# A change to a kernel

A Trainium2 kernel in Tile for eight cores. Each change is traced through the code before it is run; then its result is given, and at the end why.

## The inputs

From the reference program:

~~~python
kernel_name = 'mk_seq_postln_d2_jaxref_r8_9d0209'
~~~

The reference program's inputs, by name, type and shape, before any split over the cores:

~~~text
L0_attn_input: bfloat16 [8, 512, 128]
L0_attn_qkv: bfloat16 [128, 3, 16, 64]
L0_attn_q_bias: bfloat16 [16, 64]
L0_attn_positional: bfloat16 [32, 16, 64]
L0_attn_out_kernel: bfloat16 [1024, 128]
L0_attn_out_bias: bfloat16 [128]
L0_ffn_Wg: bfloat16 [128, 8]
L0_ffn_bg: bfloat16 [8]
L0_ffn_W1: bfloat16 [8, 128, 256]
L0_ffn_b1: bfloat16 [8, 256]
L0_ffn_W2: bfloat16 [8, 256, 128]
L0_ffn_b2: bfloat16 [8, 128]
L1_attn_wq: bfloat16 [128, 128]
L1_attn_bq: bfloat16 [128]
L1_attn_wk: bfloat16 [128, 128]
L1_attn_bk: bfloat16 [128]
L1_attn_wv: bfloat16 [128, 128]
L1_attn_bv: bfloat16 [128]
L1_attn_wo: bfloat16 [128, 128]
L1_attn_bo: bfloat16 [128]
L1_attn_wfq: bfloat16 [128, 128]
L1_attn_bfq: bfloat16 [128]
L1_attn_wfg: bfloat16 [128, 128]
L1_attn_bfg: bfloat16 [128]
L1_attn_up: bfloat16 [16, 1, 8]
L1_attn_uz: bfloat16 [16, 1, 8]
L1_ffn_gate_w: bfloat16 [128, 8]
L1_ffn_w1: bfloat16 [8, 128, 512]
L1_ffn_w2: bfloat16 [8, 512, 128]
~~~

## The kernel

This version passes the check below. Parts that the changes do not touch are left out, as marked.

~~~python
import ml_dtypes
import numpy as np
from concourse import bass, mybir
F32 = mybir.dt.float32
BF = mybir.dt.bfloat16
AF = mybir.ActivationFunctionType
ALU = mybir.AluOpType
AX = mybir.AxisListType
S_W = (3.0 * 128 * 16 * 64) ** (-0.25)
S_O = S_W * (1024 * 128) ** (-0.25)
EPS = 1e-5
CORES = ("core_a", "core_b", "hbm")
def input_shard_spec():
    return {"L0_attn_input": (CORES, None, None)}
def _const_tables():
    s, f = 512, 16
    i = np.arange(f, dtype=np.float64)
    w = 1250.0 ** (-(2 * i) / 32.0)
    t = np.arange(s, dtype=np.float64)
    ang = w[:, None] * t[None, :]
    sn, cs = np.sin(ang), np.cos(ang)
    amp = np.sqrt(2.0) * 32.0 ** (-0.5) / S_W
# ... lines 23 to 53 left out
def kernel(tc, ins, outs, stage=None):
    nc = tc.nc
    out = outs[0]
    V, A, G, T, SP = nc.vector, nc.scalar, nc.gpsimd, nc.tensor, nc.sync
    MAN = {mybir.EngineType.PE, mybir.EngineType.Activation, mybir.EngineType.DVE}
# ... lines 59 to 66 left out
    zero_d = nc.inline_tensor(np.zeros((128, 512), ml_dtypes.bfloat16), name="zeros")
    lt_d = nc.inline_tensor(np.array([[-1.0 if r < c else 0.0 for r in range(8)] for c in range(8)], np.float32), name="lt")
    cst = tc.sbuf_pool(name="cst", bufs=1)
    with cst as C, tc.sbuf_pool(name="wk", bufs=2) as W, tc.psum_pool(name="ps", bufs=2) as PS:
        made = {}
        def ct(shape, dt, name):
            if name not in made:
                made[name] = C.tile(shape, dt, name=name, tag=name)
            return made[name]
        def misc(shape, dt=F32):
            return PS.tile(shape, dt, name="m", tag="m", bufs=4)
# ... lines 78 to 99 left out
        def kt_fill(p0, p1, eng):
            for two in range(2):
                lo = 64 * (1 - two)
                eng.dma_start(out=kk4[lo:lo + 64, p0:p1, two, :], in_=kt_d[:, :].unsqueeze(1).to_broadcast([64, p1 - p0, 512]))
# ... lines 104 to 156 left out
        def late_loads(after):
            for dst in (kkz[0:1, 0, 0:1], f1[0:1, 0, 0:1], f2[0:1, 0, 0, 0:1]):
                G.tensor_copy(dst, after)
            SP.dma_start(out=kkz[:], in_=zero_d[:, :].unsqueeze(1).to_broadcast([128, 16, 512]))
            SP.dma_start(out=f1[:], in_=ins["L1_ffn_w1"][:, :, :].rearrange("e d f -> d e f"))
            SP.dma_start(out=f2[:], in_=ins["L1_ffn_w2"][:, :, :].rearrange("e (f u) d -> f e u d", u=4))
        def tb(name, rows=128):
            o, n = off[name]
            return tabs[0:rows, o:o + n]
# ... lines 166 to 189 left out
        def wq_transposes(hf):
            ps = misc([128, 4, 128], BF)
            for p in range(4):
                T.transpose(ps[:, p, :], wq[:, (4 * hf + p) * 128:(4 * hf + p + 1) * 128], ident)
            V.tensor_copy(wqT[:, 4 * hf:4 * hf + 4, :], ps[:])
        def wq_copies(hf):
            for two, a in ((0, 0), (1, 3)):
                d, x = wqr[:, 4 * hf:4 * hf + 4, a, :], wq3[:, 4 * hf:4 * hf + 4, two, :]
                if hf:
                    G.tensor_copy(d, x)
                else:
                    A.activation(d, x, AF.Copy)
        def wq_fold(p0, p1):
            ps = misc([128, p1 - p0, 128])
            for p in range(p0, p1):
                T.matmul(ps[:, p - p0, :], lhsT=wqT[:, p, :], rhs=ppbd[:, p, :], start=True, stop=True)
            V.tensor_copy(wqr[:, p0:p1, 1:3, :].rearrange("x p a h -> x p (a h)"), ps[:])
        def start():
            wm = misc([128, 128])
            def warm0(n):
                for _ in range(n):
                    T.matmul(wm[:], lhsT=onesb[:, 0:128], rhs=onesb[:, 0:128], start=True, stop=True)
# ... lines 212 to 230 left out
        def start_bias():
            ps = misc([128, 8])
            for p in range(8):
                T.matmul(ps[64:128, p:p + 1], lhsT=ppbd[:, p, 0:64], rhs=vcb[:, p:p + 1], start=True, stop=True)
                T.matmul(ps[0:64, p:p + 1], lhsT=ppbd[:, p, 64:128], rhs=vcb[:, p:p + 1], start=True, stop=True)
            V.tensor_scalar(bqr[64:128, :, 0], ps[64:128, :], 1.0 / S_W, None, ALU.mult)
            V.tensor_scalar(bqr[0:64, :, 1], ps[0:64, :], 1.0 / S_W, None, ALU.mult)
            V.tensor_scalar(bqr[0:64, :, 0], vcb[0:64, :], 1.0 / S_W, None, ALU.mult)
            V.tensor_scalar(bqr[64:128, :, 1], vcb[64:128, :], 1.0 / S_W, None, ALU.mult)
# ... lines 240 to 243 left out
        def vproj(half, j):
            ps = misc([128, 512])
            T.matmul(ps[:], lhsT=xT[:, j * 128:(j + 1) * 128], rhs=wv[:, half * 512:(half + 1) * 512], start=True, stop=True)
            A.activation(vx[j][:, half * 8:half * 8 + 8, 0:64], ps[:].rearrange("t (n h) -> t n h", h=64), AF.Copy)
        def qproj(n, h, mid=None):
            p, two, c = n // 2, n % 2, slice(256 * h, 256 * h + 256)
            ps = misc([128, 256])
            T.matmul(ps[:], lhsT=wqr[:, p, 2 * two:2 * two + 2, :].rearrange("x a h -> x (a h)"), rhs=xT[:, c], start=True, stop=True)
            if mid:
                mid()
            V.scalar_tensor_tensor(qr[:, n, c], ps[:], bqr[:, p, two:two + 1], tqs[two][:, c], ALU.add, ALU.mult)
        def kproj(p):
# ... lines 256 to 262 left out
            ks = W.tile([128, 512], BF, name="ks", tag="ks", bufs=2)
            A.activation(ks[:, lo:512], ps[:], AF.Copy)
            G.tensor_copy(kk[64:128, 2 * p + 1, :], ks[64:128, :])
            lo = 256 if p == 0 else 0
            V.tensor_copy(kk[0:64, 2 * p, lo:512], ks[0:64, lo:512])
        def score(dst, n, j, q0, q1):
            T.matmul(dst, lhsT=kk[:, n, j * 128:(j + 1) * 128], rhs=qr[:, n, q0:q1], start=True, stop=True)
        def causal(ap_list, pattern):
            G.affine_select(ap_list, ap_list, pattern=pattern, compare_op=ALU.is_ge, fill=0.0, base=0, channel_multiplier=-1)
        SC = S_W / 8.0
        units = [(0, n) for n in range(16)] + [(2, n) for n in range(16)] + [(3, n) for n in range(16)]
        def s0(u, P0):
            i, n = u
            s = P0.tile([128, 512], F32, name="S0", tag="S0", bufs=2)
            if i == 0:
                score(s[:, 0:256], n, 0, 0, 256)
                score(s[:, 256:384], n, 1, 128, 256)
            else:
                for j in range(i + 1):
                    score(s[:, j * 128:(j + 1) * 128], n, j, i * 128, (i + 1) * 128)
            return s
        def exp0(u, s):
            i, n = u
            w = 512 if i == 3 else 384
            pt = W.tile([128, 512], BF, name=("pta", "", "ptb", "ptc")[i], tag="pt", bufs=6)
            A.activation(pt[:, 0:w], s[:, 0:w], AF.Exp, scale=SC)
            if i == 0:
                causal(pt[:, 0:384].rearrange("k (c b) -> k c b", b=128)[:, 0:3:2, :], [[0, 2], [1, 128]])
            else:
                causal(pt[:, i * 128:(i + 1) * 128], [[1, 128]])
            return pt
        def pv0(u, pt, st, P0):
            i, n = u
            if i == 0:
                if n % 2 == 0:
                    st["o"] = P0.tile([128, 2, 2, 65], F32, name="o0", tag="o0", bufs=2)
# ... lines 299 to 306 left out
            else:
                if n % 4 == 0:
                    st["o"] = P0.tile([128, 4, 65], F32, name="o0", tag="o0", bufs=2)
# ... lines 310 to 312 left out
                if n % 4 == 3:
                    V.reciprocal(rl[:, i, n - 3:n + 1], o[:, :, 64])
                    V.tensor_tensor(osb[:, i, n - 3:n + 1, :], o[:, :, 0:64],
                                    rl[:, i, n - 3:n + 1].unsqueeze(2).to_broadcast([128, 4, 64]), ALU.mult)
        bg = []
        def advance():
            for g in list(bg):
                if next(g, "end") == "end":
                    bg.remove(g)
        def unsafe(rs, shape):
            b0 = ct(shape, F32, "x2o_2")
            b1_ = ct(shape, F32, "x2o_3")
            bad = ct([128, 1], F32, "uns2")
            badb = ct([128, 1], BF, "uns3")
            V.tensor_scalar(b0[:], rs, 1e-25, None, ALU.is_lt)
            V.scalar_tensor_tensor(b1_[:], rs, 1e20, b0[:], ALU.is_gt, ALU.add, accum_out=bad[:])
            V.tensor_copy(badb[:], bad[:])
            return badb
        def rows(s, scale, vs, d, dst):
            mx = W.tile([128, 1], F32, name="mx", tag="mx", bufs=2)
            V.tensor_reduce(mx[:], s, AX.X, ALU.max)
            V.tensor_scalar(mx[:], mx[:], -scale, None, ALU.mult)
            pr = W.tile([128, 512], BF, name="pr", tag="pt", bufs=6)
# ... lines 336 to 339 left out
            pt = W.tile([128, 4, 128], BF, name="prT", tag="pt", bufs=6)
# ... lines 341 to 344 left out
            lr = W.tile([128, 1], F32, name="lr", tag="lr", bufs=2)
            V.reciprocal(lr[:], o[:, d:d + 1])
            V.tensor_scalar(dst, o[:, 0:d], lr[:], None, ALU.mult)
        K = {}
# ... lines 349 to 384 left out
            G.memset(bvo[:], 0.0)
            one1 = onesb[0:1, 0:1]
            ps = misc([1, 2, 128])
            T.matmul(ps[:, 0, :], lhsT=vb[:, 0:1], rhs=w1s["wfq"][:], start=True, stop=False)
            T.matmul(ps[:, 0, :], lhsT=vb[:, 0:1], rhs=w1s["wfg"][:], start=False, stop=False)
            T.matmul(ps[:, 0, :], lhsT=one1, rhs=r1["bfq"][:], start=False, stop=False)
            T.matmul(ps[:, 0, :], lhsT=one1, rhs=r1["bfg"][:], start=False, stop=True)
            T.matmul(ps[:, 1, :], lhsT=vb[:, 2:3], rhs=w1s["wo"][:], start=True, stop=False)
            T.matmul(ps[:, 1, :], lhsT=one1, rhs=r1["bo"][:], start=False, stop=True)
            V.tensor_copy(bc_row[:], ps[:, 0, :])
            V.tensor_copy(bvo[0:1, :], ps[:, 1, :])
            yield
            upz = ct([128, 2, 16], BF, "upz")
            up1 = ct([128, 2, 16], BF, "up1")
            for k in range(2):
                G.tensor_scalar(upz[:, k, :], tb("m16"), vcol[:, 11 + k:12 + k], -2.0, ALU.mult, ALU.mult)
                G.tensor_scalar(up1[:, k, :], tb("m16"), vcol[:, 11 + k:12 + k], None, ALU.mult)
            yield
            bqk = ct([128, 8], F32, "bqk")
            ps = misc([128, 8])
            for k in range(2):
                for a in range(4):
                    T.matmul(ps[:, 4 * k + a:4 * k + a + 1], lhsT=bpad[:, k, a, :, :].rearrange("o g r -> o (g r)"), rhs=one1, start=True, stop=True)
            V.tensor_scalar(bqk[:, 0:4], ps[:, 0:4], 8.0 ** -0.5, None, ALU.mult)
            V.tensor_copy(bqk[:, 4:8], ps[:, 4:8])
            yield
            G.tensor_scalar(wqp[:, :, :, 0:8], w1s["wq"][:].rearrange("x (a g d) -> x a g d", a=4, g=4), 8.0 ** -0.5, None, ALU.mult)
            G.tensor_copy(wkp[:, :, :, 0:8], w1s["wk"][:].rearrange("x (a g d) -> x a g d", a=4, g=4))
            kcb = ct([128, 4, 512], BF, "kcb")
            K.update(kcb=kcb, bgB=bgB, wqp=wqp, wkp=wkp, cf=cf, xb=xb, b1T=b1T, wc=wc, wgl=wgl,
                     bc_row=bc_row, bvo=bvo, upz=upz, up1=up1, bqk=bqk)
            for _ in range(6):
                yield
            for a in range(4):
                V.tensor_scalar(kcb[:, a, :], tb("kc"), bqk[:, 4 + a:5 + a], None, ALU.add)
                yield
        def stats(pre, mv):
            st = W.tile([128, 6], F32, name="st", tag="st", bufs=4)
            V.bn_stats(st[:], pre)
            V.bn_aggr(mv, st[:])
        def rstd(rs, var):
            A.activation(rs, var, AF.Ln, bias=epsc[:])
            A.activation(rs, rs, AF.Exp, scale=-0.5)
        x1 = ct([128, 4, 128], F32, "x1")
        x2 = ct([128, 4, 128], F32, "x2")
        x2b = ct([128, 4, 128], BF, "x2b")
        x3 = ct([128, 4, 128], F32, "x3")
        x2T = ct([128, 512], BF, "x2T")
        xs = ct([128, 3], F32, "xs")
        kk1 = ct([128, 4, 512], BF, "kk1")
        x2q = x2T[:].rearrange("x (p i) -> x i p", i=4)
        def to_rows(i):
            SP.dma_start(out=x3[32 * i:32 * i + 32, :, :], in_=x2[:, i, :])
        def post0(tl, act, pad=True):
            nt, N, c0, tag = len(tl), 128 * len(tl), 128 * tl[0], f"_{tl[0]}"
            mv = ct([128, nt, 2], F32, "mv" + tag)
            rs = ct([128, nt], F32, "rs" + tag)
            for k, i in enumerate(tl):
                ot = W.tile([128, 8, 128], BF, name="ot", tag="ot", bufs=2)
                ps = misc([128, 8, 128], BF)
                for c in range(8):
                    T.transpose(ps[:, c, :], osb[:, i, 2 * c:2 * c + 2, :].rearrange("t n h -> t (n h)"), ident)
                yield
                if act(k):
                    A.activation(ot[:], ps[:], AF.Copy)
                else:
                    V.tensor_copy(ot[:], ps[:])
                yield
                ps = misc([128, 128])
                for c in range(8):
                    T.matmul(ps[:], lhsT=ot[:, c, :], rhs=wo0[:, c, :], start=c == 0, stop=c == 7)
                yield
                V.scalar_tensor_tensor(x1[:, i, :], ps[:], S_O, K["xb"][:, i, :], ALU.mult, ALU.add)
                stats(x1[:, i, :], mv[:, k, :])
            yield
            rstd(rs[:], mv[:, :, 1])
            yield
            for k, i in enumerate(tl):
                V.tensor_scalar(x1[:, i, :], x1[:, i, :], mv[:, k, 0:1], rs[:, k:k + 1], ALU.subtract, ALU.mult)
            yield
            xt16 = ct([128, N], BF, "xt16" + tag)
            xtl = ct([128, N], BF, "xtl" + tag)
            ps = misc([128, N])
            for k, i in enumerate(tl):
                T.transpose(ps[:, k * 128:(k + 1) * 128], x1[:, i, :], id32[:])
            yield
            A.activation(xt16[:], ps[:], AF.Copy)
            V.tensor_tensor(xtl[:], ps[:], xt16[:], ALU.subtract)
            yield
            def up(e0):
                hh = W.tile([128, 2, 2, N], BF, name="h", tag=f"hm{nt}", bufs=3)
                if nt == 2:
                    for e in (e0, e0 + 1):
                        ph = misc([128, 2, N])
                        for u in range(2):
                            T.matmul(ph[:, u, :], lhsT=w1[:, e, bass.ds(u, 128, step=2)], rhs=xt16[:], start=True, stop=True)
                        for u in range(2):
                            if act(e):
                                A.activation(hh[:, e - e0, u, :], ph[:, u, :], AF.Relu, bias=K["b1T"][:, u, e:e + 1])
                            else:
                                V.tensor_scalar(hh[:, e - e0, u, :], ph[:, u, :], K["b1T"][:, u, e:e + 1], 0.0, ALU.add, ALU.max)
                else:
                    ph = misc([128, 2, 2, N])
                    for e in (e0, e0 + 1):
                        for u in range(2):
                            T.matmul(ph[:, e - e0, u, :], lhsT=b1[:, bass.ds(u, 128, step=2)], rhs=sel[:, e, 0:N], start=True, stop=False)
                            T.matmul(ph[:, e - e0, u, :], lhsT=w1[:, e, bass.ds(u, 128, step=2)], rhs=xt16[:], start=False, stop=True)
                    if act(e0 // 2):
                        A.activation(hh[:], ph[:], AF.Relu)
                    else:
                        V.tensor_scalar(hh[:], ph[:], 0.0, None, ALU.max)
                return hh
            lg = misc([128, nt, 8])
            for k in range(nt):
                T.matmul(lg[:, k, :], lhsT=xt16[:, k * 128:(k + 1) * 128], rhs=wgb[:], start=True, stop=False)
                T.matmul(lg[:, k, :], lhsT=xtl[:, k * 128:(k + 1) * 128], rhs=wgb[:], start=False, stop=True)
            hs = {0: up(0)}
            lt = ct([128, nt, 8], F32, "lt" + tag)
            V.tensor_tensor(lt[:], lg[:], K["bgB"][:].unsqueeze(1).to_broadcast([128, nt, 8]), ALU.add)
            m8 = ct([128, nt, 8], F32, "m8" + tag)
            for k in range(nt):
                V.max(m8[:, k, :], lt[:, k, :])
            ee = ct([128, nt, 8], F32, "ee" + tag)
            V.tensor_tensor(ee[:], lt[:], m8[:, :, 0:1].to_broadcast([128, nt, 8]), ALU.subtract)
            yield
            A.activation(ee[:], ee[:], AF.Exp)
            hs[2] = up(2)
            yield
            cu = ct([128, nt, 8], F32, "cu" + tag)
            den = ct([128, nt], F32, "den" + tag)
            for k in range(nt):
                V.scalar_tensor_tensor(cu[:, k, :], lt[:, k, :], m8[:, k, 1:2], ee[:, k, :], ALU.is_ge, ALU.mult, accum_out=den[:, k:k + 1])
            V.reciprocal(den[:], den[:])
            V.tensor_tensor(cu[:], cu[:], den[:].unsqueeze(2).to_broadcast([128, nt, 8]), ALU.mult)
            def combine(e0, y):
                for e in (e0, e0 + 1):
                    for k, i in enumerate(tl):
                        if nt == 1 and e % 2 == 1:
                            if e == 1:
                                V.tensor_scalar(x2o[:], y[:, k, e - e0, :], cu[:, k, e:e + 1], None, ALU.mult)
                            else:
                                V.scalar_tensor_tensor(x2o[:], y[:, k, e - e0, :], cu[:, k, e:e + 1], x2o[:], ALU.mult, ALU.add)
                        else:
                            V.scalar_tensor_tensor(x2[:, i, :], y[:, k, e - e0, :], cu[:, k, e:e + 1],
                                                   (x1 if e == 0 else x2)[:, i, :], ALU.mult, ALU.add)
                if nt == 1 and e0 == 6:
                    V.tensor_tensor(x2[:, tl[0], :], x2[:, tl[0], :], x2o[:], ALU.add)
            x2o = ct([128, 128], F32, "x2o" + tag) if nt == 1 else None
            y = None
            if nt == 1:
                hs[4] = up(4)
                yield
            for e0 in range(0, 8, 2):
                y0, y = y, misc([128, nt, 2, 128])
                for e in (e0, e0 + 1):
                    for k in range(nt):
                        T.matmul(y[:, k, e - e0, :], lhsT=sel[:, e, :], rhs=b2[:], start=True, stop=False)
                        for u in range(2):
                            T.matmul(y[:, k, e - e0, :], lhsT=hs[e0][:, e - e0, u, k * 128:(k + 1) * 128], rhs=w2[:, e, u, :],
                                     start=False, stop=u == 1)
                if nt == 1 and e0 == 0:
                    hs[6] = up(6)
                if e0 > 0:
                    combine(e0 - 2, y0)
                if tl[0] == 3 and e0 == 4:
                    pc = c_early()
                if tl[0] == 3 and e0 == 6:
                    warm(WM[0])
                yield
                if e0 + 4 < 8 and nt == 2:
                    hs[e0 + 4] = up(e0 + 4)
                    yield
            combine(6, y)
            for k, i in enumerate(tl):
                stats(x2[:, i, :], mv[:, k, :])
            yield
            rstd(rs[:], mv[:, :, 1])
            yield
            for k, i in enumerate(tl):
                V.tensor_scalar(x2b[:, i, :], x2[:, i, :], mv[:, k, 0:1], rs[:, k:k + 1], ALU.subtract, ALU.mult)
            yield
            ps = misc([128, N], BF)
            for k, i in enumerate(tl):
                T.transpose(ps[:, k * 128:(k + 1) * 128], x2b[:, i, :], ident)
            yield
            g = {0: 0, 2: 1, 3: 2}[tl[0]]
            A.activation(x2T[:, c0:c0 + N], ps[:], AF.Copy, accum_out=xs[:, g:g + 1])
            for k, i in enumerate(tl):
                G.tensor_scalar(x2[:, i, :], x2[:, i, :], mv[:, k, 0:1], rs[:, k:k + 1], ALU.subtract, ALU.mult)
                to_rows(i)
            yield
            if tl[0] == 3:
                c_mean(pc)
                set_up_p(0, 1)
            na = 4 // nt
            for b in range(nt):
                ps = misc([128, na, N])
                for a in range(na):
                    T.matmul(ps[:, a, :], lhsT=K["wkp"][:, na * b + a, :, :].rearrange("x g r -> x (g r)"), rhs=x2T[:, c0:c0 + N], start=True, stop=True)
                V.tensor_tensor(kk1[:, na * b:na * b + na, c0:c0 + N], ps[:], K["kcb"][:, na * b:na * b + na, c0:c0 + N], ALU.add)
                if tl[0] != 3:
                    yield
            for gr in range(4):
                r = slice(32 * gr, 32 * gr + 32)
                SP.dma_start(out=kkz[:].rearrange("x (a g) k -> x a g k", g=4)[r, :, gr, c0:c0 + N], in_=kk1[r, :, c0:c0 + N])
            if tl[0] == 3:
                set_up_a(0, 1)
                pq0 = set_up_q(0)
                set_up_p(1, 4)
                warm(WM[1])
                set_up_b(0, 1)
            for j in tl:
                ps = misc([128, 128])
                T.matmul(ps[:], lhsT=x2T[:, j * 128:(j + 1) * 128], rhs=w1s["wv"][:], start=True, stop=True)
                if act(1):
                    A.activation(v1[j][:, :, 0:8], ps[:].rearrange("t (n d) -> t n d", d=8), AF.Copy)
                else:
                    V.tensor_copy(v1[j][:, :, 0:8], ps[:].rearrange("t (n d) -> t n d", d=8))
                if tl[0] != 3:
                    yield
            if tl[0] == 3:
                warm(WM[2])
                set_up_c(0)
                set_up_d(0, pq0)
# ... lines 609 to 616 left out
        def c_early():
            ps = misc([128, 1])
            T.matmul(ps[:], lhsT=K["bc_row"][:], rhs=ones32[:, 0:1], start=True, stop=False)
            for g in range(2):
                T.matmul(ps[:], lhsT=K["wgl"][:], rhs=xs[:, g:g + 1], start=False, stop=False)
            return ps
        def c_mean(ps):
            T.matmul(ps[:], lhsT=K["wgl"][:], rhs=xs[:, 2:3], start=False, stop=True)
            V.tensor_copy(ccol[:], ps[:])
        def set_up_p(i0, i1):
            c = slice(i0 * 128, i1 * 128)
            ps = misc([128, (i1 - i0) * 128])
            T.matmul(ps[:].rearrange("k (i p) -> k i p", p=128), lhsT=K["wc"][:], rhs=x2q[:, i0:i1, :], start=True, stop=True)
            V.tensor_scalar(th[:, c], ps[:], ccol[:], 15.0, ALU.add, ALU.min)
        def set_up_a(i0, i1):
            c = slice(i0 * 128, i1 * 128)
            A.activation(th[:, c], th[:, c], AF.Exp, scale=2.0)
            A.activation(th[:, c], th[:, c], AF.Ln, bias=1.0)
            A.activation(thb[:, c], th[:, c], AF.Exp, scale=-1.0)
        def set_up_b(i0, i1):
            ps = misc([128, i1 - i0, 32])
            for i in range(i0, i1):
                T.matmul(ps[:, i - i0, :], lhsT=thb[:, i * 128:(i + 1) * 128], rhs=K["upz"][:].rearrange("k a n -> k (a n)"), start=True, stop=False)
                T.matmul(ps[:, i - i0, :], lhsT=onesb[:, 0:128], rhs=K["up1"][:].rearrange("k a n -> k (a n)"), start=False, stop=True)
            t = slice(i0, i1)
            A.activation(wz[:, t, :], ps[:], AF.Exp, scale=-1.0)
            A.activation(wz[:, t, :], wz[:, t, :], AF.Ln, bias=1.0)
            A.activation(g3[:, t, 0, :], wz[:, t, 16:32], AF.Exp, scale=2.0)
            A.activation(sg[:, t, :], wz[:, t, 0:16], AF.Exp, scale=-1.0)
            V.scalar_tensor_tensor(g3[:, t, 1, :], sg[:, t, :], -0.5, g3[:, t, 0, :], ALU.add, ALU.mult)
            V.scalar_tensor_tensor(g3[:, t, 2, :], sg[:, t, :], -0.5, g3[:, t, 1, :], ALU.add, ALU.mult)
        def set_up_c(i):
            ci = K["cf"][:, i, :, :, :].rearrange("t a g r -> t r (a g)")
            V.tensor_copy(ci[:, 8:11, :], g3[:, i, :, :])
            V.tensor_tensor(ci[:, 11:14, :], g3[:, i, :, :], ci[:, 8:11, :], ALU.subtract)
            V.tensor_copy(ci[:, 14, :], g3[:, i, 0, :])
        def set_up_q(i):
            ps = misc([128, 4, 128])
            T.matmul(ps[:], lhsT=sel[0:1, 1, :], rhs=sel[0:1, 0:4, :], start=True, stop=False)
            for a in range(4):
                T.matmul(ps[:, a, :], lhsT=K["wqp"][:, a, :, :].rearrange("x g r -> x (g r)"), rhs=x2q[:, i, :], start=False, stop=False)
            return ps
        def set_up_d(i, ps=None):
            for a in range(4):
                if ps is None and a == 0:
                    pq = misc([128, 4, 128])
                if ps is None:
                    T.matmul(pq[:, a, :], lhsT=K["wqp"][:, a, :, :].rearrange("x g r -> x (g r)"), rhs=x2q[:, i, :], start=True, stop=False)
                T.matmul((ps or pq)[:, a, :], lhsT=K["cf"][:, i, a, :, :].rearrange("t g r -> t (g r)"), rhs=ident, start=False, stop=ps is None or a == 3)
            ps = ps or pq
            for a0, a1 in ((0, 1), (1, 4)) if i == 0 else ((0, 4),):
                V.tensor_tensor(qqa[:, i, a0:a1, :], ps[:, a0:a1, :], K["bqk"][:, a0:a1].unsqueeze(2).to_broadcast([128, a1 - a0, 128]), ALU.add)
        WM = (20, 8, 14)
        warmer = []
        def warm(n):
            for r in range(n):
                T.matmul(warmer[0][:, r % 4, :], lhsT=ident, rhs=tb("kc")[:, 0:128], start=True, stop=True)
        def set_up_rest():
            set_up_a(1, 4)
            yield from [None] * 4
            set_up_b(1, 4)
            yield from [None] * 4
            for i in (1, 2, 3):
                set_up_c(i)
                yield
                set_up_d(i)
                yield
        with tc.psum_pool(name="p0", bufs=2) as P0:
            start()
            qproj(0, 0, start_bias)
            kproj(0)
            s = s0(units[0], P0)
            qproj(1, 0)
            wq_fold(1, 4)
            vproj(0, 0)
            qproj(2, 0)
            kproj(1)
            vproj(0, 1)
            vjobs = {4: (1, 0), 5: (1, 1), 9: (0, 2), 10: (0, 3), 11: (1, 2), 13: (1, 3)}
            st = {}
            pts = {}
            def step(t):
                nonlocal s
                if t < 48:
                    pts[t] = exp0(units[t], s)
                if t + 1 < 48:
                    s = s0(units[t + 1], P0)
                if t + 3 < 16:
                    qproj(t + 3, 0)
                if 0 <= t - 11 < 16:
                    qproj(t - 11, 1)
                if t >= 2:
                    pv0(units[t - 2], pts.pop(t - 2), st, P0)
                if t % 2 == 0 and t // 2 + 2 < 8:
                    kproj(t // 2 + 2)
                if t in vjobs:
                    vproj(*vjobs[t])
                if t == 1:
                    wq_transposes(1)
                    wq_copies(1)
                if t == 2:
                    wq_fold(4, 8)
                if t == 6:
                    bg.append(prep())
                if t == 13:
                    late_loads(qr[0:1, 14, 0:1])
                if t == 18:
                    bg.append(post0((0, 1), lambda e: e in (0, 1, 3, 4, 6)))
                if t == 34:
                    bg.append(post0((2,), lambda e: True))
                advance()
            with tc.manual_schedule(engines={mybir.EngineType.PE}):
                for t in range(16):
                    step(t)
            for t in range(16, 50):
                step(t)
        cxs = ct([128, 4, 16, 8], BF, "cxs")
        yt16 = ct([128, 4, 128], BF, "yt16")
        ytl = ct([128, 4, 128], BF, "ytl")
        msk = ct([128, 4, 8], BF, "msk")
        ysb = ct([128, 4, 128], F32, "ysb")
        def s1(t, P1):
            i, n = t // 16, t % 16
            s = P1.tile([128, 4, 128], F32, name="S1", tag="S1", bufs=3)
            for j in range(4):
                T.matmul(s[:, j, :], lhsT=kkz[:, n, j * 128:(j + 1) * 128], rhs=qq[i][:, n // 4, :], start=True, stop=True)
            return s
        def exp1(s):
            pt = W.tile([128, 4, 128], BF, name="pt1", tag="pt", bufs=6)
            A.activation(pt[:], s[:], AF.Exp)
            return pt
        def pv1(t, pt, o):
            n = t % 16
            for j in range(4):
                T.matmul(o[:, n, :], lhsT=pt[:, j, :], rhs=v1[j][:, n, :], start=j == 0, stop=j == 3)
        def evac1(i, o):
            V.reciprocal(rl1[:, i, :], o[:, :, 8])
            V.tensor_tensor(cxs[:, i, :, :], o[:, :, 0:8], rl1[:, i, :].unsqueeze(2).to_broadcast([128, 16, 8]), ALU.mult)
        def chain1(i, o, gap=1):
            evac1(i, o)
            yield from [None] * gap
            ps = misc([128, 128], BF)
            T.transpose(ps[:], cxs[:, i, :, :].rearrange("t n d -> t (n d)"), ident)
            cxT = W.tile([128, 128], BF, name="cxT", tag="cxT", bufs=2)
            V.tensor_copy(cxT[:], ps[:])
            yield from [None] * gap
            ps = misc([128, 128])
            T.matmul(ps[:], lhsT=cxT[:], rhs=w1s["wo"][:], start=True, stop=False)
            T.matmul(ps[:], lhsT=onesb[:, 0:128], rhs=K["bvo"][:], start=False, stop=True)
            V.tensor_tensor(x3[:, i, :], ps[:], x3[:, i, :], ALU.add)
            mv = W.tile([128, 1, 2], F32, name="mv", tag="mv", bufs=2)
            rs = W.tile([128, 1], F32, name="rs", tag="rs", bufs=2)
            stats(x3[:, i, :], mv[:, 0, :])
            yield
            rstd(rs[:], mv[:, :, 1])
            yield
            V.tensor_scalar(x3[:, i, :], x3[:, i, :], mv[:, 0, 0:1], rs[:, 0:1], ALU.subtract, ALU.mult)
            yield from [None] * gap
            ps = misc([128, 128])
            T.transpose(ps[:], x3[:, i, :], id32[:])
            V.tensor_copy(yt16[:, i, :], ps[:])
            V.tensor_tensor(ytl[:, i, :], ps[:], yt16[:, i, :], ALU.subtract)
            vr[i] = mv, rs
            yield from [None] * gap
            lg = misc([128, 8])
            T.matmul(lg[:], lhsT=yt16[:, i, :], rhs=gwb[:], start=True, stop=False)
            T.matmul(lg[:], lhsT=ytl[:, i, :], rhs=gwb[:], start=False, stop=True)
            m8 = W.tile([128, 8], F32, name="n8", tag="n8", bufs=2)
            V.max(m8[:], lg[:])
            ee = W.tile([128, 8], F32, name="e1", tag="e1", bufs=2)
            V.tensor_scalar(msk[:, i, :], lg[:], m8[:, 0:1], None, ALU.is_ge)
            V.tensor_scalar(ee[:], lg[:], m8[:, 0:1], None, ALU.subtract)
            A.activation(ee[:], ee[:], AF.Exp, accum_out=pw[:, i:i + 1])
        vr = {}
        def ffn_parts(i):
            mp = ct([128, 4, 8], F32, "mp4")
            hs, ys = {}, {}
            def up(e, P1=None):
                ph = P1.tile([128, 4, 128], F32, name="S1", tag="S1", bufs=3) if P1 else misc([128, 4, 128])
                for u in range(4):
                    T.matmul(ph[:, u, :], lhsT=f1[:, e, bass.ds(u, 128, step=4)], rhs=yt16[:, i, :], start=True, stop=True)
                hs[e] = h = W.tile([128, 4, 128], BF, name="h1", tag="h1", bufs=4)
                if e in RELU1[i]:
                    A.activation(h[:], ph[:], AF.Relu)
                else:
                    V.tensor_scalar(h[:], ph[:], 0.0, None, ALU.max)
            def down(e, fill=0):
                ys[e] = y = misc([128, 128])
                for _ in range(fill):
                    T.matmul(y[:], lhsT=ident, rhs=tri, start=True, stop=True)
                for u in range(4):
                    T.matmul(y[:], lhsT=hs[e][:, u, :], rhs=f2[:, e, u, :], start=u == 0, stop=u == 3)
            def combine(e):
                V.scalar_tensor_tensor(ysb[:, i, :], ys[e][:], mp[:, i, e:e + 1], (x3 if e == 0 else ysb)[:, i, :], ALU.mult, ALU.add)
            def gates():
                V.reciprocal(pw[:, i:i + 1], pw[:, i:i + 1])
                V.tensor_scalar(mp[:, i, :], msk[:, i, :], pw[:, i:i + 1], None, ALU.mult)
            def norm_b():
                mv, rs = vr[i]
                V.tensor_scalar(mvb[:, i, 0:1], mv[:, 0, 1:2], rs[:], rs[:], ALU.mult, ALU.mult)
                rstd(r0[:, i:i + 1], mvb[:, i, 0:1])
                G.tensor_scalar(oB[:, i, :], x3[:, i, :], r0[:, i:i + 1], None, ALU.mult)
            def norm_a():
                st = W.tile([128, 6], F32, name="st", tag="st", bufs=4)
                V.bn_stats(st[:], ysb[:, i, :])
                V.bn_aggr(mvb[:, i, 1:3], st[:])
                rr = W.tile([128, 1], F32, name="rr", tag="rr", bufs=2)
                rstd(rr[:], mvb[:, i, 2:3])
                if i == 3:
                    V.tensor_scalar(oA[:, i, :], ysb[:, i, :], mvb[:, i, 1:2], keep[:, 3:4], ALU.subtract, ALU.mult)
                    final(2)
                    V.scalar_tensor_tensor(ob[:, 3, :], oA[:, 3, :], rr[:], oB[:, 3, :], ALU.mult, ALU.add)
                else:
                    G.tensor_scalar(oA[:, i, :], ysb[:, i, :], mvb[:, i, 1:2], rr[:], ALU.subtract, ALU.mult)
                    G.tensor_tensor(oA[:, i, :], oA[:, i, :], oB[:, i, :], ALU.subtract)
            return up, down, combine, gates, norm_b, norm_a
        def ffn1(i, parts):
            up, down, combine, gates, norm_b, norm_a = parts
            for e in range(8):
                up(e)
                if e >= 3:
                    combine(e - 3)
                yield
                if e >= 2:
                    down(e - 2)
                if e == 2:
                    gates()
                if e == 3:
                    norm_b()
                yield
            down(6)
            combine(5)
            yield
            down(7)
            combine(6)
            yield
            combine(7)
            norm_a()
        def positions():
            ps = misc([128, 4, 8])
            T.matmul(ps[:].rearrange("t i e -> t (i e)"), lhsT=cap[:].to_broadcast([1, 128]), rhs=ones32[:, 0:32], start=True, stop=False)
            for i in range(4):
                for j in range(4):
                    T.matmul(ps[:, i, :], lhsT=tri if j <= i else tris, rhs=msk[:, j, :], start=False, stop=False)
            return ps
        def counts(badb, slot, dst):
            ps = misc([1, 9])
            for i in range(4):
                T.matmul(ps[:, 0:8], lhsT=onesb[:, 0:1], rhs=msk[:, i, :], start=i == 0, stop=i == 3)
            T.matmul(ps[:, 8:9], lhsT=badb[:], rhs=onesb[:, 0:1], start=True, stop=True)
            V.tensor_copy(cnt[:], ps[:])
            inc = cc.remote_dma_broadcast_einops(dst[:], cnt[:], remote_sem=cc.sems[slot], repeat="R p f -> S p R f")
            cc.wait_inc(cc.sems[slot], inc, acquire=[dst[:]])
        def keeps(src, ps):
            om = ct([1, 8, 8], F32, "om")
            thr = ct([1, 8], F32, "thr")
            V.tensor_tensor(om[:], src[:, :, 0:8], ltr[:].unsqueeze(2).to_broadcast([1, 8, 8]), ALU.mult)
            V.tensor_reduce(thr[:], om[:].rearrange("p r e -> p e r"), AX.X, ALU.add)
            T.matmul(ps[:], lhsT=ones32[:], rhs=thr[:].unsqueeze(1).to_broadcast([1, 4, 8]), start=False, stop=True)
            pq = ct([128, 4, 8], F32, "pq")
            V.tensor_tensor(pq[:], ps[:], msk[:], ALU.mult)
            V.tensor_reduce(keep[:], pq[:], AX.X, ALU.add)
            V.tensor_scalar(keep[:], keep[:], 0.0, None, ALU.is_gt)
        def final(i):
            V.scalar_tensor_tensor(ob[:, i, :], oA[:, i, :], keep[:, i:i + 1], oB[:, i, :], ALU.mult, ALU.add)
        def bcast(slot, dst, i0, i1):
            return cc.remote_dma_broadcast_einops(dst, ob[:, i0:i1, :].rearrange("p i d -> p (i d)"), remote_sem=cc.sems[slot], repeat="R p f -> S p R f")
        def outs_(slot, inc, dst, i0, i1):
            cc.wait_inc(cc.sems[slot], inc, acquire=[dst])
            SP.dma_start(out=out[:, :, :].rearrange("r (p i) d -> p r i d", i=4)[:, :, i0:i1, :],
                         in_=dst.rearrange("p r (i d) -> p r i d", d=128))
        mvb = ct([128, 4, 3], F32, "mvb")
        r0 = ct([128, 4], F32, "r0")
        pw = ct([128, 4], F32, "pw")
        oA = ct([128, 4, 128], F32, "oA")
        oB = ct([128, 4, 128], F32, "oB")
        cap = ct([1, 1], F32, "cap")
        G.memset(cap[:], 160.5)
        keep = ct([128, 4], F32, "keep")
        cnt = ct([1, 9], F32, "cnt")
        allc = ct([1, 8, 9], F32, "allc")
        allc2 = ct([1, 8, 9], F32, "allc2")
        flag = ct([1, 1], mybir.dt.int32, "flag")
        ob = ct([128, 4, 128], BF, "ob")
        oall = [ct([128, 8, 256], BF, "oallA"), ct([128, 8, 256], BF, "oallB"), kk[:, 0:8, :]]
        groups = [list(range(8))]
        RELU1 = ((1, 3, 5), (1, 3, 5), (1, 2, 3, 4, 5, 6, 7), (0, 1, 2, 3, 4, 5, 6, 7))
        bg.append(post0((3,), lambda e: True))
        with tc.psum_pool(name="p1", bufs=2) as P1:
            with tc.manual_schedule(engines=MAN):
                dm = P1.tile([128, 4, 128], F32, name="o1", tag="o1", bufs=1)
                warmer.append(dm)
                rounds = 0
                while bg:
                    if rounds < 2 and len(bg) > 1:
                        next(bg[0])
                    else:
                        advance()
                    rounds += 1
            def with_max():
                neg = wq[:, 0:896]
                for h in range(0, 128, 16):
                    SP.dma_start(out=neg[h:h + 16, :], in_=neg_d[h:h + 16, :])
                with tc.For_i(0, 16, 1) as n:
                    with tc.For_i(0, 4, 1) as i:
                        s = misc([128, 512])
                        q = qr[:, bass.ds(n, 1), bass.ds(i * 128, 128)].rearrange("p o k -> p (o k)")
                        T.matmul(s[:], lhsT=q, rhs=kk[:, bass.ds(n, 1), :].rearrange("p o k -> p (o k)"), start=True, stop=False)
                        T.matmul(s[:], lhsT=ident, rhs=neg[:, bass.ds(384 - i * 128, 512)], start=False, stop=True)
                        rows(s[:], SC, lambda j: vx[j][:, bass.ds(n, 1), :].rearrange("p o k -> p (o k)"), 64,
                             osb[:, bass.ds(i, 1), bass.ds(n, 1), :].rearrange("p i o k -> p (i o k)"))
                with tc.For_i(0, 4, 1) as i:
                    def at(t):
                        return t[:, bass.ds(i, 1), :].rearrange("p o k -> p (o k)")
                    ot = W.tile([128, 8, 128], BF, name="ot", tag="ot", bufs=2)
                    ps = misc([128, 8, 128], BF)
                    for c in range(8):
                        T.transpose(ps[:, c, :], osb[:, bass.ds(i, 1), 2 * c:2 * c + 2, :].rearrange("t o n h -> t (o n h)"), ident)
                    A.activation(ot[:], ps[:], AF.Copy)
                    ps = misc([128, 128])
                    for c in range(8):
                        T.matmul(ps[:], lhsT=ot[:, c, :], rhs=wo0[:, c, :], start=c == 0, stop=c == 7)
                    xa = ct([128, 128], F32, "x2o_3")
                    mv = ct([128, 2], F32, "s_mv")
                    rs = ct([128, 1], F32, "s_rs")
                    V.scalar_tensor_tensor(xa[:], ps[:], S_O, at(K["xb"]), ALU.mult, ALU.add)
                    def norm(dst, src):
                        stats(src, mv[:])
                        rstd(rs[:], mv[:, 1:2])
                        G.tensor_scalar(dst, src, mv[:, 0:1], rs[:], ALU.subtract, ALU.mult)
                    norm(xa[:], xa[:])
                    xh = ct([128, 128], BF, "xt16_3")
                    xl = ct([128, 128], BF, "xtl_3")
                    ps = misc([128, 128])
                    T.transpose(ps[:], xa[:], id32[:])
                    V.tensor_copy(xh[:], ps[:])
                    V.tensor_tensor(xl[:], ps[:], xh[:], ALU.subtract)
                    lg = misc([128, 8])
                    T.matmul(lg[:], lhsT=xh[:], rhs=wgb[:], start=True, stop=False)
                    T.matmul(lg[:], lhsT=xl[:], rhs=wgb[:], start=False, stop=True)
                    lt = ct([128, 8], F32, "s_lt")
                    m8 = ct([128, 8], F32, "s_m8")
                    ee = ct([128, 8], F32, "s_ee")
                    cu = ct([128, 8], F32, "s_cu")
                    den = ct([128, 1], F32, "s_den")
                    V.tensor_tensor(lt[:], lg[:], K["bgB"][:], ALU.add)
                    V.max(m8[:], lt[:])
                    V.tensor_scalar(ee[:], lt[:], m8[:, 0:1], None, ALU.subtract)
                    A.activation(ee[:], ee[:], AF.Exp)
                    V.scalar_tensor_tensor(cu[:], lt[:], m8[:, 1:2], ee[:], ALU.is_ge, ALU.mult, accum_out=den[:])
                    V.reciprocal(den[:], den[:])
                    G.tensor_scalar(cu[:], cu[:], den[:], None, ALU.mult)
                    with tc.For_i(0, 8, 1) as e:
                        se = sel[:, bass.ds(e, 1), :].rearrange("p o c -> p (o c)")
                        ph = misc([128, 2, 128])
                        for u in range(2):
                            T.matmul(ph[:, u, :], lhsT=b1[:, bass.ds(u, 128, step=2)], rhs=se, start=True, stop=False)
                            T.matmul(ph[:, u, :], lhsT=w1[:, bass.ds(e, 1), bass.ds(u, 128, step=2)].rearrange("p o c -> p (o c)"), rhs=xh[:], start=False, stop=True)
                        h = W.tile([128, 2, 128], BF, name="hs", tag="pt", bufs=6)
                        A.activation(h[:], ph[:], AF.Relu)
                        y = misc([128, 128])
                        T.matmul(y[:], lhsT=se, rhs=b2[:], start=True, stop=False)
                        for u in range(2):
                            T.matmul(y[:], lhsT=h[:, u, :], rhs=w2[:, bass.ds(e, 1), u, :].rearrange("p o c -> p (o c)"), start=False, stop=u == 1)
                        V.scalar_tensor_tensor(xa[:], y[:], cu[:, bass.ds(e, 1)], xa[:], ALU.mult, ALU.add)
                    norm(at(x2), xa[:])
                    G.tensor_copy(at(x2b), at(x2))
                    ps = misc([128, 128], BF)
                    T.transpose(ps[:], at(x2b), ident)
                    cols = bass.ds(i * 128, 128)
                    V.tensor_copy(x2T[:, cols], ps[:])
                    ps = misc([128, 4, 128])
                    for a in range(4):
                        T.matmul(ps[:, a, :], lhsT=K["wkp"][:, a, :, :].rearrange("x g r -> x (g r)"), rhs=x2T[:, cols], start=True, stop=True)
                    V.tensor_tensor(kk1[:, :, cols], ps[:], K["kcb"][:, :, cols], ALU.add)
                    for gr in range(4):
                        r = slice(32 * gr, 32 * gr + 32)
                        SP.dma_start(out=kkz[:].rearrange("x (a g) k -> x a g k", g=4)[r, :, gr, cols], in_=kk1[r, :, cols])
                    ps = misc([128, 128])
                    T.matmul(ps[:], lhsT=x2T[:, cols], rhs=w1s["wv"][:], start=True, stop=True)
                    V.tensor_copy(v1a[:, bass.ds(i, 1), :, 0:8].rearrange("t o n d -> t (o n) d"), ps[:].rearrange("t (n d) -> t n d", d=8))
                for i in range(4):
                    to_rows(i)
                G.memset(xs[:, 1:3], 0.0)
                V.tensor_reduce(xs[:, 0:1], x2T[:], AX.X, ALU.add)
                c_mean(c_early())
                set_up_p(0, 4)
                set_up_a(0, 4)
# ... lines 1005 to 1036 left out
                with tc.For_i(0, 4, 1) as i:
                    def at(t):
                        return t[:, bass.ds(i, 1), :].rearrange("p o k -> p (o k)")
                    def col(t):
                        return t[:, bass.ds(i, 1)]
                    ps = misc([128, 128], BF)
                    T.transpose(ps[:], cxs[:, bass.ds(i, 1), :, :].rearrange("t o n d -> t (o n d)"), ident)
                    cxT = W.tile([128, 128], BF, name="cxT", tag="cxT", bufs=2)
# ... lines 1045 to 1082 left out
                    with tc.For_i(0, 8, 1) as e:
# ... lines 1084 to 1086 left out
                        h = W.tile([128, 4, 128], BF, name="hs1", tag="pt", bufs=6)
# ... lines 1088 to 1096 left out
            def both(i, o):
                yield from chain1(i, o, 2)
                yield from ffn1(i, parts[i])
            parts = [ffn_parts(i) for i in range(4)]
            bg.append(set_up_rest())
            with tc.manual_schedule(engines={mybir.EngineType.PE}):
                ss = {0: s1(0, P1), 1: s1(1, P1)}
                pts = {}
                o = None
                for t in range(66):
# ... lines 1107 to 1111 left out
                    if t >= 2 and n == 0:
                        o = P1.tile([128, 16, 9], F32, name="o1", tag="o1", bufs=1)
                    for tt in () if t < 2 or n < 3 else range(t - 5, t - 1) if n == 3 else (t - 2,):
                        pv1(tt, pts.pop(tt), o)
                    if t >= 2 and n == 15 and t < 65:
                        bg.append(both(t // 16 - 1, o))
                    if t < 64:
                        advance()
            al = {mybir.EngineType.PE, mybir.EngineType.Activation, mybir.EngineType.DVE}
            with tc.manual_schedule(engines=al):
                assert len(bg) == 1, bg
                bg.clear()
                last = chain1(3, o)
                up, down, combine, gates, norm_b, norm_a = parts[2]
                next(last)
                gates()
                up(3, P1)
                down(0)
                up(4, P1)
                combine(0)
                next(last)
                down(1)
                up(5, P1)
                combine(1)
                next(last)
                down(2)
                next(last)
                up(6, P1)
                down(3)
# ... lines 1141 to 1144 left out
                down(4, 6)
                next(last)
                combine(3)
                next(last)
                down(5)
                combine(4)
                next(last, None)
            with tc.collective(replica_groups=groups, shared_outs=[allc[:], allc2[:], oall[0][:], oall[1][:], oall[2]], sems=5) as cc:
                with tc.manual_schedule(engines=al):
# ... lines 1154 to 1209 left out
~~~

## The check

Each version is built for the chip and then run in the instruction-level simulator with its race detector on. The run must end, and the outputs must be finite and agree with the reference within bounds. A version can fail by a data race, a semaphore race, a deadlock, NaN or inf, wrong values, a read of memory that it has not written, or a refusal by the build. The simulator fills memory that was never written with NaN and refuses most reads of bytes that still belong to an earlier tile. Tile gives a tile its slot at its first write; tiles of one tag take their slots in the order in which the code first writes them, while other ready work may be reordered; a deadlock over slots is found when the kernel is built.

## Change 1, to the kernel above

~~~diff
--- before.py
+++ after.py
@@ -472,7 +472,7 @@
             V.tensor_tensor(xtl[:], ps[:], xt16[:], ALU.subtract)
             yield
             def up(e0):
-                hh = W.tile([128, 2, 2, N], BF, name="h", tag=f"hm{nt}", bufs=3)
+                hh = W.tile([128, 2, 2, N], BF, name="h", tag="h1" if tl[0] == 3 else f"hm{nt}", bufs=4 if tl[0] == 3 else 3)
                 if nt == 2:
                     for e in (e0, e0 + 1):
                         ph = misc([128, 2, N])
@@ -722,7 +722,7 @@
                     late_loads(qr[0:1, 14, 0:1])
                 if t == 18:
                     bg.append(post0((0, 1), lambda e: e in (0, 1, 3, 4, 6)))
-                if t == 34:
+                if t == 43:
                     bg.append(post0((2,), lambda e: True))
                 advance()
             with tc.manual_schedule(engines={mybir.EngineType.PE}):
@@ -908,10 +908,9 @@
                 warmer.append(dm)
                 rounds = 0
                 while bg:
-                    if rounds < 2 and len(bg) > 1:
-                        next(bg[0])
-                    else:
-                        advance()
+                    advance()
+                    if rounds < 9:
+                        warm(5)
                     rounds += 1
             def with_max():
                 neg = wq[:, 0:896]
~~~

### Trace

1. Hunks, in order.
 - `up`: `hh` for `tl[0] == 3` moves from tag `hm1` (3 slots) to tag `h1` (4 slots), which `ffn_parts.up` also uses.
 - `step`: `post0((2,))`, called B, is appended at t = 43 instead of t = 34. C is `post0((3,))`, A is `post0((0, 1))`.
 - Drain loop: the two head-start rounds are replaced by `advance()` every round, with `warm(5)` in rounds 0 to 8, which writes `dm` (tag `o1`).

2. Tag `h1`. With nt = 1, `hh` is [128,2,2,128] BF, 512 × 2 = 1024 bytes; the FFN's `h` is [128,4,128] BF, also 1024 bytes. Both sites give bufs=4, and B still keeps `hm1` with 3, so no slot grows. C writes h0, h2, h4 and h6: four tiles in four slots, no wait. Their last readers are C's down matmuls, before `ffn_parts.up` writes anything. B's h6 is written after the e0=0 matmuls that read its h0, so three slots serve.

3. Segments of a one-tile `post0`, split at yields: 1 transposes; 2 copy; 3 matmul; 4 stats; 5 rstd; 6 x1; 7 transposes; 8 xt16; 9 lg and up(0); 10 up(2); 11 up(4); 12 e0=0 and up(6); 13 e0=2; 14 e0=4 and, in C, `c_early`; 15 e0=6; 16 combine; 17 rstd; 18 x2b; 19 transpose; 20 x2T and xs; then in B 21 kk1; 22 kkz and v1; 23 end; in C all of this is in 21, the last.
 The append precedes `advance()` in the same trip, so t = 43..49 runs segments 1 to 7 of B. A has 29 segments from t = 18 and ends at t = 46. Hence round r runs B's segment 8+r, then C's segment 1+r. The parts of `prep` not printed do not enter this count.

4. Does `c_early` read `xs[:, 1:2]` before it is written? The writer is `A.activation(x2T[:, c0:c0 + N], ps[:], AF.Copy, accum_out=xs[:, g:g + 1])` in B's segment 20, round 12. The reader is `T.matmul(ps[:], lhsT=K["wgl"][:], rhs=xs[:, g:g + 1], ...)` in C's segment 14, round 13. The write is one round ahead, so the tracked dependency is read-after-write. Column 0 came from A long before.

5. `set_up_p(0, 1)` reads `x2q`, a stride over all of `x2T`. It stands in C's segment 21, round 20; B wrote columns 256..383 in round 12, and C's own columns come in round 19. `osb[:, 2]` is complete at t = 33 (unit 31 plus two), before t = 43; `osb[:, 3]` is complete at t = 49, before round 0.

6. Can the four `m` slots lock, with PE, Activation and DVE in code order? Allocation by round:
 - r0 C ps1; r1 B lg, ph0; r2 B ph2, C ps3; r3 B ph4. ps1 is read in r1, lg within its own segment.
 - r4 B y0, ph6; r5 y2; r6 y4 and C ps7; r7 y6; r8 C lg, ph0; r9 ph2; r10 ph4. Each is consumed within its round or the next.
 - r11 B ps19, C y0, ph6; r12 C y2. ps19 is read in r12 before y2.
 - r13 B kk1, C y4, then pc; y2 is still live until `combine(2, y2)`, which precedes pc. At most four are held.
 - r14 B v1, C y6; r18 C ps19; r20 `c_mean` ends pc.
 The long holder pc is followed by v1, y6 and ps19 only, each read within its round or the next. The next tile, in `set_up_p`, comes after `V.tensor_copy(ccol[:], ps[:])`. No first write precedes in code the last use of the tile it must replace.

7. Does interleaving break an accumulation? pc stays open from r13 to r20 with start=False matmuls. The Trainium skill's PSUM page says a `first_mm` clears bits across its whole bank and the written quadrants. Every `m` tile is padded to its own bank, and pc's is not released until `c_mean`, so B's and C's start=True matmuls clear other banks.

8. `warm(5)`: indices 0,1,2,3,0 of `dm[:, r % 4, :]`, bf16 `ident` and `tb("kc")[:, 0:128]`, an output of 128 fp32 columns, within a bank. `warmer.append(dm)` precedes the loop. `dm` is now first written in round 0 rather than at `warm(WM[0])`; its bank belonged to P0, whose last readers, the `pv0` evacuations of t = 49, stand earlier in code. All writers are TensorE; the next `o1` tile is first written in the later P1 loop.

9. Do B and C share scratch otherwise? `mv`, `rs`, `xt16`, `xtl`, `lt`, `cu` and `x2o` carry `_2` or `_3`. `ot` has two slots; B's is last read in segment 3 at t = 45. `st` tiles die within `stats`. The kkz writes touch disjoint columns, and `late_loads` was issued at t = 13. Dropping the unguarded `next(bg[0])` loses no wait: `advance` removes finished generators, and `bg` is empty before `set_up_rest` is appended.

10. Forecast: no fault found on the printed lines. The riskiest access is `c_early` on `xs[:, 1:2]`, closed by the `accum_out` line one round earlier; next is pc's hold on one of the four `m` slots, which needs no fifth. A pass is expected.

Verdict before the run: it passes the check (chance of passing: 86 in 100).

### Result

The version passed the check.

## Why change 1 passed

A near version read memory that it had not written, or went out of bounds:

~~~text
concourse.bass_interp.WorkerFailure: Worker process crashed during simulation: 1 (exit code 1), 2 (exit code 1), 3 (exit code 1), 4 (exit code 1), 5 (exit code 1), 6 (exit code 1), 7 (exit code 1), 8 (exit code 1)
Worker 1 raised RuntimeError: Attempt to read data for sbuf tensor xs_226 (id: 65) accessed memory that's uninitialized
(The other workers' errors are in this exception's `raised`, and on stderr.)
~~~

From that version to this one:

~~~diff
--- before.py
+++ after.py
@@ -723,5 +723,5 @@
                 if t == 18:
                     bg.append(post0((0, 1), lambda e: e in (0, 1, 3, 4, 6)))
-                if t == 46:
+                if t == 43:
                     bg.append(post0((2,), lambda e: True))
                 advance()
@@ -911,5 +911,5 @@
                     advance()
                     if rounds < 9:
-                        warm(6)
+                        warm(5)
                     rounds += 1
             def with_max():
~~~

The weakest point is the head start of `post0((2,))` over `post0((3,))`, because `c_early` reads `xs[:, g:g + 1]` for g = 0 and 1, and outside `with_max` column 1 is written only by the earlier generator's `A.activation(x2T[:, c0:c0 + N], ps[:], AF.Copy, accum_out=xs[:, g:g + 1])`. That write is in its segment 20; the read is in segment 14 of the other generator, which runs in round 13.

With `if t == 43:`, trips 43 to 49 run seven segments, so segment 20 falls in round 12, one round before the read. With `if t == 46:` only four have run, segment 20 falls in round 15, and the read in round 13 comes first in code order. Dependencies follow code order, so no later write can feed that read. This rule comes from the programming model.

The near run reports uninitialized `xs_226` and does not name the column. The printed lines leave only column 1: column 0 was written at t = 41, and column 2 is written in segment 20 of `post0((3,))`, before `c_mean` reads it in segment 21. The second hunk, `warm(6)` against `warm(5)`, only changes the number of matmuls into `dm` and touches no `xs`. A start at t = 44 would put write and read in the same round, with the writer earlier in `bg` (not run).

On a chip. No chip run of this version is shown, and a pass in the simulator leaves that open.

The trace in hindsight. The forecast was right. Step 4 decided it: the `xs` write in round 12 against the read in round 13, recounted from the yields and correct. The run settles the doubt of step 6: the build found no deadlock with `pc` held across rounds 13 to 20, and step 8's early write of `dm` brought no fault. Step 8 names the `pv0` evacuations of t = 49 as the last readers of the old bank. Those are printed, `V.reciprocal(rl[...` and `V.tensor_tensor(osb[...`, and they are the last reads of `o0`. Which old bank `dm` takes is not shown; if it was one of `S0`, its last reader is the `AF.Exp` activation of `exp0` at t = 47 at the latest, which also stands earlier in code.

To carry over. When a change moves the start of one interleaved generator or drops its head-start rounds, count the yields to each value that another generator reads, and check that the write still precedes that read in code order.
